# A change to a kernel

A Trainium2 kernel in Tile for eight cores. Each change is traced through the code before it is run; then its result is given, and at the end why.

## The inputs

From the reference program:

~~~python
kernel_name = 'mk_perceiver_d1_seqx_r8_101271'
~~~

The reference program's inputs, by name, type and shape, before any split over the cores:

~~~text
x: bfloat16 [2, 128, 256]
ctx_2048: bfloat16 [2, 2048, 256]
L0_xattn_Wq: bfloat16 [256, 256]
L0_xattn_Wk: bfloat16 [256, 256]
L0_xattn_Wv: bfloat16 [256, 256]
L0_attn_W_qkv: bfloat16 [256, 768]
L0_attn_b_qkv: bfloat16 [768]
L0_attn_W_out: bfloat16 [256, 256]
L0_attn_b_out: bfloat16 [256]
L0_ffn_gate_w: bfloat16 [64, 256]
L0_ffn_w_gate_up: bfloat16 [64, 352, 256]
L0_ffn_w_down: bfloat16 [64, 256, 176]
L0_ffn_ws_gate_up: bfloat16 [704, 256]
L0_ffn_ws_down: bfloat16 [256, 352]
~~~

## The kernel

This version passes the check below.

~~~python
import math
import concourse.bass as bass
from concourse import mybir
from concourse.bass import MemoryType
from concourse.masks import make_identity
from contextlib import ExitStack
BF = mybir.dt.bfloat16
F32 = mybir.dt.float32
ACT = mybir.ActivationFunctionType
ALU = mybir.AluOpType
AX = mybir.AxisListType
ET = mybir.EngineType
HG = ("core_b", "hbm")
ALL8 = ("core_a", "core_b", "hbm")
def input_shard_spec():
    return {
        "x": ("core_a", None, None),
        "ctx_2048": ("core_a", None, None),
        "L0_xattn_Wk": (HG, None),
        "L0_xattn_Wv": (HG, None),
        "L0_attn_W_qkv": (None, HG),
        "L0_attn_b_qkv": (HG,),
        "L0_ffn_w_gate_up": (ALL8, None, None),
        "L0_ffn_w_down": (ALL8, None, None),
        "L0_ffn_ws_down": (None, ALL8),
    }
def bc(ap, axis, n):
    ap = ap.unsqueeze(axis)
    shape = list(ap.shape)
    shape[axis] = n
    return ap.to_broadcast(shape)
def kernel(tc, ins, outs):
    with ExitStack() as es:
        _kernel(tc, ins, outs, es)
def _kernel(tc, ins, outs, es):
    nc = tc.nc
    full = lambda h: h[tuple(slice(None) for _ in h.shape)]
    ins = {n: full(h) for n, h in ins.items()}
    out = full(outs[0])
    x_d, ctx_d = ins["x"], ins["ctx_2048"]
    groups = [list(range(8))]
    cst = es.enter_context(tc.tile_pool(name="cst", bufs=1))
    wrk = es.enter_context(tc.tile_pool(name="wrk", bufs=2))
    region = tc.manual_schedule(engines={ET.PE, ET.Activation, ET.DVE, ET.SP, ET.Pool})
    region.__enter__()
    xs = cst.tile([128, 256], BF, name="xs")
    wkv = cst.tile([128, 2, 128], BF, name="wkv")
    wq = cst.tile([128, 2, 256], BF, name="wq")
    ctx = cst.tile([128, 16, 256], BF, name="ctx")
    starts, chunks = [0, 2, 4, 8, 12], [2, 2, 4, 4, 4]
    def load_ctx(c):
        s, n = starts[c], chunks[c]
        nc.sync.dma_start(
            out=ctx[:, s : s + n, :],
            in_=ctx_d[0, s * 128 : (s + n) * 128, :].rearrange("(p n) d -> p n d", n=n),
        )
    nc.scalar.dma_start(out=wq[:], in_=ins["L0_xattn_Wq"].rearrange("(o p) d -> p o d", p=128))
    nc.scalar.preload_act_table_set("natural_log_exp_and_others")
    nc.sync.dma_start(out=xs[:], in_=x_d[0])
    load_ctx(0)
    nc.sync.dma_start(out=wkv[:, 0, :], in_=ins["L0_xattn_Wk"].rearrange("r (h d) -> (r h) d", h=2))
    nc.sync.dma_start(out=wkv[:, 1, :], in_=ins["L0_xattn_Wv"].rearrange("r (h d) -> (r h) d", h=2))
    for c in range(1, 5):
        load_ctx(c)
    ps = es.enter_context(tc.tile_pool(name="ps", bufs=1, space=MemoryType.PSUM))
    cnt = [0, 0, 0]
    def bk(b, shape, dt=F32):
        cnt[0] += 1
        return ps.tile(shape, dt, name=f"b{b}_{cnt[0]}", offset=2048 * b, bufs=1)
    def ps_s():
        cnt[1] += 1
        return bk(2 * ((cnt[1] + 1) % 2), [128, 2, 512])
    def ps_tr(shape, dt=BF):
        cnt[2] += 1
        return bk(4 + cnt[2] % 2, shape, dt)
    def ps_pj(shape):
        return bk(6, shape)
    ones = cst.tile([128, 128], BF, name="ones")
    nc.vector.memset(ones[:], 1.0)
    eps5 = cst.tile([128, 1], F32, name="eps5")
    nc.vector.memset(eps5[:], 1e-5)
    eps6 = cst.tile([128, 1], F32, name="eps6")
    nc.vector.memset(eps6[:], 1e-6)
    pid = nc.vector.partition_id()
    grp = pid % 4
    bat = pid // 4
    idf = cst.tile([128, 128], F32, name="idf")
    make_identity(nc, idf[:])
    idb = cst.tile([128, 128], BF, name="idb")
    nc.vector.tensor_copy(idb[:], idf[:])
    acc = bk(7, [128, 2, 128])
    def warm(n):
        for _ in range(n):
            nc.tensor.matmul(
                acc[:, 0, :], lhsT=ones[:], rhs=ones[:], start=True, stop=True, skip_group_check=True
            )
    warm(22)
    wgu_d = ins["L0_ffn_w_gate_up"]
    gu = cst.tile([128, 2, 11, 256], BF, name="gu")
    wd = cst.tile([128, 2, 8, 176], BF, name="wd")
    wqkv = cst.tile([128, 2, 192], BF, name="wqkv")
    wout = cst.tile([64, 4, 256], BF, name="wout")
    bout = cst.tile([128, 256], BF, name="bout")
    bqkv = cst.tile([128, 192], BF, name="bqkv")
    gw = cst.tile([64, 256], BF, name="gw")
    sgu = cst.tile([44, 2, 256], BF, name="sgu")
    sd = cst.tile([128, 2, 44], BF, name="sd")
    nc.sync.dma_start(out=wqkv[:], in_=ins["L0_attn_W_qkv"].rearrange("(k p) n -> p k n", p=128))
    for s in range(2):
        nc.sync.dma_start(
            out=gu[:, s], in_=wgu_d[:, s * 176 : (s + 1) * 176, :].rearrange("e (j i) d -> e j i d", i=11)
        )
    nc.sync.dma_start(out=wout[:], in_=ins["L0_attn_W_out"].rearrange("(g p) n -> p g n", p=64))
    nc.sync.dma_start(out=bqkv[:], in_=ins["L0_attn_b_qkv"].partition_broadcast(128))
    nc.sync.dma_start(out=bout[:], in_=ins["L0_attn_b_out"].partition_broadcast(128))
    nc.sync.dma_start(out=gw[:], in_=ins["L0_ffn_gate_w"])
    for hh in range(2):
        nc.sync.dma_start(
            out=wd[:, hh], in_=ins["L0_ffn_w_down"][:, hh * 128 : (hh + 1) * 128, :].rearrange("e p f -> p e f")
        )
    wsg = ins["L0_ffn_ws_gate_up"].rearrange("(s f) d -> f s d", s=2)
    nc.sync.dma_start(out=sgu[:], in_=wsg[bass.ds(nc.sync.partition_id() * 44, 44), :, :])
    nc.sync.dma_start(out=sd[:], in_=ins["L0_ffn_ws_down"].rearrange("(k p) f -> p k f", p=128))
    vaug = cst.tile([128, 16, 8, 32], BF, name="vaug")
    for v in range(4):
        nc.gpsimd.memset(vaug[:, 4 * v : 4 * v + 4, :, 8:9], 1.0)
    qz = cst.tile([128, 4, 512], BF, name="qz")
    nc.gpsimd.memset(qz[:], 0.0)
    vs = cst.tile([128, 4, 17], BF, name="vs")
    mpad = cst.tile([128, 4, 32], BF, name="mpad")
    qk = cst.tile([128, 2, 4, 32], BF, name="qk")
    wc = cst.tile([128, 2, 192], BF, name="wc")
    qh = cst.tile([128, 544], BF, name="qh")
    nc.vector.memset(qh[:], 0.0)
    st1 = wrk.tile([128, 6], F32, name="st1")
    mv1 = wrk.tile([128, 2], F32, name="mv1")
    nc.vector.bn_stats(st1[:], xs[:])
    nc.vector.bn_aggr(mv1[:], st1[:])
    xc = wrk.tile([128, 256], BF, name="xc")
    nc.vector.tensor_scalar(xc[:], xs[:], mv1[:, 0:1], None, op0=ALU.subtract)
    epsq = wrk.tile([128, 1], F32, name="epsq")
    def cp(eng, o, i):
        nc.vector.tensor_copy(o, i) if eng == "v" else nc.scalar.copy(o, i)
    kT = cst.tile([128, 8, 128], BF, name="kT")
    U = [dict() for _ in range(5)]
    def stepA(u, eng="v"):
        s, n = starts[u], chunks[u]
        ptr = ps_tr([128, n, 2, 128])
        for t in range(n):
            for k in range(2):
                nc.tensor.transpose(ptr[:, t, k, :], ctx[:, s + t, k * 128 : (k + 1) * 128], idb[:])
        cT = wrk.tile([128, 4, 2, 128], BF, name="cT")
        nc.vector.tensor_copy(cT[:, 0:n], ptr[:])
        U[u]["cT"] = cT
    def stepB(u, pk):
        n, cT = chunks[u], U[u]["cT"]
        for t in range(n):
            for k in range(2):
                nc.tensor.matmul(pk[:, t, :], lhsT=cT[:, t, k, :], rhs=wkvT[:, k, :], start=(k == 0), stop=(k == 1))
        U[u]["pk"] = pk
    def kview(t, n, s):
        return t.rearrange("p n (h d s) -> p (n h) d s", h=8, s=2)[:, :, :, s]
    def stepB2(u):
        n = chunks[u]
        kv = wrk.tile([128, 4, 128], BF, name="kv")
        nc.vector.tensor_copy(kv[:, 0:n], U[u]["pk"][:, 0:n])
        U[u]["kv"] = kv
    def stepC(u):
        s, n = starts[u], chunks[u]
        kv = U[u]["kv"][:, 0:n]
        ksq = wrk.tile([128, 32, 8], F32, name="ksq")
        nc.gpsimd.tensor_tensor(ksq[:, 0 : 8 * n], kview(kv, n, 0), kview(kv, n, 0), op=ALU.mult)
        nc.gpsimd.tensor_copy(vaug[:, s : s + n, :, 0:8].rearrange("p n h d -> p (n h) d"), kview(kv, n, 1))
        U[u]["ksq"] = ksq
    def stepD(u):
        n = chunks[u]
        ssk = wrk.tile([128, 32], F32, name="ssk", bufs=5)
        nc.vector.tensor_reduce(ssk[:, 0 : 8 * n], U[u]["ksq"][:, 0 : 8 * n], axis=AX.X, op=ALU.add)
        U[u]["ssk"] = ssk
    def stepE(u):
        m = 8 * chunks[u]
        lnk = wrk.tile([128, 32], F32, name="lnk")
        nc.scalar.activation(lnk[:, 0:m], U[u]["ssk"][:, 0:m], ACT.Ln, bias=eps6[:], scale=0.125)
        rk = wrk.tile([128, 32], F32, name="rk", bufs=5)
        nc.scalar.activation(rk[:, 0:m], lnk[:, 0:m], ACT.Exp, scale=-0.5)
        U[u]["rk"] = rk
    def stepF(u, src):
        m = 8 * chunks[u]
        kh = wrk.tile([128, 32, 8], BF, name="kh", bufs=5)
        nc.vector.tensor_tensor(kh[:, 0:m], src, bc(U[u]["rk"][:, 0:m], 2, 8), op=ALU.mult)
        U[u]["kh"] = kh
    def stepG(u):
        s, n = starts[u], chunks[u]
        pkt = ps_tr([128, n // 2, 128])
        khf = U[u]["kh"][:].rearrange("p a d -> p (a d)")
        for t in range(n // 2):
            nc.tensor.transpose(pkt[:, t, :], khf[:, t * 128 : (t + 1) * 128], idb[:])
        nc.vector.tensor_copy(kT[:, s // 2 : (s + n) // 2, :], pkt[:])
    def lnk(u):
        m = 8 * chunks[u]
        U[u]["lnk"] = wrk.tile([128, 32], F32, name="lnk")
        nc.scalar.activation(U[u]["lnk"][:, 0:m], U[u]["ssk"][:, 0:m], ACT.Ln, bias=eps6[:], scale=0.125)
    def rk(u):
        m = 8 * chunks[u]
        U[u]["rk"] = wrk.tile([128, 32], F32, name="rk", bufs=5)
        nc.scalar.activation(U[u]["rk"][:, 0:m], U[u]["lnk"][:, 0:m], ACT.Exp, scale=-0.5)
    wqT = cst.tile([128, 2, 2, 32], BF, name="wqT")
    pwq = bk(0, [128, 4, 128], BF)
    for k in range(2):
        for o in range(2):
            nc.tensor.transpose(pwq[:, 2 * k + o, :], wq[:, o, k * 128 : (k + 1) * 128], idb[:])
    pxc = bk(1, [128, 2, 128], BF)
    for k in range(2):
        nc.tensor.transpose(pxc[:, k, :], xc[:, k * 128 : (k + 1) * 128], idb[:])
    p = bk(4, [128, 2, 128], BF)
    for v in range(2):
        nc.tensor.transpose(p[:, v, :], wkv[:, v, :], idb[:])
    nc.vector.tensor_copy(wqT[:].rearrange("p k o c -> p (k o) c"), pwq[:, :, bass.ds(grp * 32, 32)])
    nc.vector.tensor_scalar(epsq[:], mv1[:, 1:2], 1e-5, 1e-6, op0=ALU.add, op1=ALU.mult)
    xcT = cst.tile([128, 2, 128], BF, name="xcT")
    nc.vector.tensor_copy(xcT[:], pxc[:])
    wkvT = cst.tile([128, 2, 128], BF, name="wkvT")
    nc.scalar.copy(wkvT[:].rearrange("p k (v r) -> p v r k", v=2), p[:].rearrange("p v (r k) -> p v r k", k=2))
    stepA(0)
    pq = bk(1, [128, 64])
    for k in range(2):
        nc.tensor.matmul(
            pq[:], lhsT=xcT[:, k, :], rhs=wqT[:, k].rearrange("p o c -> p (o c)"), start=(k == 0), stop=(k == 1)
        )
    sq = wrk.tile([128, 64], F32, name="sq")
    nc.scalar.activation(sq[:], pq[:], ACT.Square)
    ssq = wrk.tile([128, 8], F32, name="ssq")
    nc.vector.tensor_reduce(ssq[:], sq[:].rearrange("p (h d) -> p h d", d=8), axis=AX.X, op=ALU.add)
    lnq = wrk.tile([128, 8], F32, name="lnq")
    nc.scalar.activation(lnq[:], ssq[:], ACT.Ln, bias=epsq[:], scale=0.125)
    rq = wrk.tile([128, 8], F32, name="rq")
    stepA(1)
    pk0 = bk(2, [128, 2, 128])
    stepB(0, pk0)
    pk1 = bk(6, [128, 2, 128])
    stepB(1, pk1)
    def ksqa(u, pk):
        ksq_ = wrk.tile([128, 32, 8], F32, name="ksq")
        nc.scalar.activation(ksq_[:, 0:16], kview(pk[:], 2, 0), ACT.Square)
        U[u]["ksq"] = ksq_
    ksqa(0, pk0)
    nc.scalar.activation(rq[:], lnq[:], ACT.Exp, scale=-0.5)
    ksqa(1, pk1)
    stepD(0)
    lnk(0)
    for c in range(2):
        nc.vector.tensor_tensor(
            qh[:].rearrange("p (h x) -> p h x", x=136)[:, :, 64 * c : 64 * c + 64].rearrange(
                "p h (o y) -> p o h y", o=2
            )[:, :, :, 0:8],
            pq[:].rearrange("p (o h d) -> p o h d", o=2, d=8),
            bc(rq[:].rearrange("p (o h) -> p o h", o=2), 3, 8), op=ALU.mult,
        )
    pqT = [bk(0, [128, 2, 128], BF), bk(3, [128, 2, 128], BF)]
    for c in range(4):
        nc.tensor.transpose(pqT[c // 2][:, c % 2, :], qh[:, 128 * c : 128 * c + 128], idb[:])
    ptr2 = ps_tr([128, 4, 2, 128])
    for i in range(4):
        for k in range(2):
            nc.tensor.transpose(ptr2[:, i, k, :], ctx[:, 4 + i, k * 128 : (k + 1) * 128], idb[:])
    stepD(1)
    rk(0)
    lnk(1)
    qbd = cst.tile([128, 4, 128], BF, name="qbd")
    qbdf = qbd[:].rearrange("p h q -> p (h q)")
    stepF(0, kview(pk0[:], 2, 0))
    nc.scalar.copy(qbd[:, 2:4], pqT[1][:])
    nc.vector.tensor_copy(qbd[:, 0:2], pqT[0][:])
    rk(1)
    pkt0 = bk(1, [128, 128], BF)
    nc.tensor.transpose(pkt0[:], U[0]["kh"][:].rearrange("p a d -> p (a d)")[:, 0:128], idb[:])
    nc.vector.tensor_copy(kT[:, 0, :], pkt0[:])
    nc.scalar.copy(vaug[:, 0:2, :, 0:8].rearrange("p n h d -> p (n h) d"), kview(pk0[:], 2, 1))
    stepF(1, kview(pk1[:], 2, 0))
    U[2]["cT"] = wrk.tile([128, 4, 2, 128], BF, name="cT")
    nc.vector.tensor_copy(U[2]["cT"][:, 0:2], ptr2[:, 0:2])
    nc.scalar.copy(vaug[:, 2:4, :, 0:8].rearrange("p n h d -> p (n h) d"), kview(pk1[:], 2, 1))
    nc.vector.tensor_copy(U[2]["cT"][:, 2:4], ptr2[:, 2:4])
    sps, pts = {}, {}
    def S(t):
        sp = ps_s()
        for j in range(2):
            r = 64 * (t % 2) + 32 * j
            if t < 5 or t in (8, 12):
                nc.tensor.matmul(
                    sp[:, j, :], lhsT=kT[r : r + 32, t // 2, :], rhs=qbdf[r : r + 32, :], start=True, stop=True,
                    tile_position=(r, 0),
                )
            else:
                nc.tensor.matmul(sp[:, j, :], lhsT=kT[:, t // 2, :], rhs=qz[:, r // 32, :], start=True, stop=True)
        sps[t] = sp
    def E(t):
        pt = wrk.tile([128, 2, 4, 128], BF, name="p", bufs=4)
        nc.scalar.activation(pt[:].rearrange("p j h q -> p j (h q)"), sps[t][:], ACT.Exp, scale=float(8 ** -0.5))
        pts[t] = pt
    pv = acc[:, 0, 0:72].rearrange("p (j h d) -> p j h d", j=2, h=4)
    def PV(t):
        for j in range(2):
            for h in range(4):
                nc.tensor.matmul(
                    pv[:, j, h, :], lhsT=pts[t][:, j, h, :], rhs=vaug[:, t, 4 * j + h, 0:9],
                    start=(t == 0 and j == 0 and h == 0), stop=(t == 15), skip_group_check=True,
                )
    guT = cst.tile([128, 2, 2, 11, 128], BF, name="guT")
    wdT = cst.tile([128, 12, 256], BF, name="wdT")
    sguT = cst.tile([128, 2, 2, 128], BF, name="sguT")
    gwT = cst.tile([128, 2, 64], BF, name="gwT")
    wdf = wd[:].rearrange("p h e f -> p h (e f)")
    def trG(s, i0, n, eng):
        p = ps_tr([128, 2, 4, 128])
        for k in range(2):
            for i in range(n):
                nc.tensor.transpose(p[:, k, i, :], gu[:, s, i0 + i, k * 128 : (k + 1) * 128], idb[:])
        cp(eng, guT[:, s, :, i0 : i0 + n, :], p[:, :, 0:n, :])
    held = []
    def trD(i0, n, eng):
        p = ps_tr([128, n, 2, 128])
        for i in range(n):
            for k in range(2):
                nc.tensor.transpose(p[:, i, k, :], wdf[:, k, i0 + i :: 11], idb[:])
        held.append((wdT[:, i0 : i0 + n, :].rearrange("p i (k h) -> p i k h", k=2), p))
        if eng:
            trD_evac(eng)
    def trD_evac(eng):
        o, p = held.pop()
        cp(eng, o, p[:])
    def trS(p):
        psg = p[:, 0:176].rearrange("p (s k f) -> p s k f", s=2, k=2)
        for s in range(2):
            for k in range(2):
                nc.tensor.transpose(psg[:, s, k, :], sgu[:, s, k * 128 : (k + 1) * 128], idb[0:44, 0:44])
        psd = p[0:44, 256:512].rearrange("p (k h) -> p k h", k=2)
        for k in range(2):
            nc.tensor.transpose(psd[:, k, :], sd[:, k, :], idb[:])
        pgw = p[:, 512:640].rearrange("p (k e) -> p k e", k=2)
        for k in range(2):
            nc.tensor.transpose(pgw[:, k, :], gw[:, k * 128 : (k + 1) * 128], idb[0:64, 0:64])
        nc.scalar.copy(sguT[:, :, :, 0:44], psg)
        nc.scalar.copy(wdT[0:44, 11, :].rearrange("p (k h) -> p k h", k=2), psd)
        nc.scalar.copy(gwT[:], pgw)
    def prep(u, step):
        if step == "A":
            stepA(u)
        elif step == "B":
            pk = ps_pj([128, chunks[u], 128])
            stepB(u, pk)
        elif step == "B2":
            stepB2(u)
            stepC(u)
        elif step == "D":
            stepD(u)
        elif step == "E":
            stepE(u)
        elif step == "F":
            stepF(u, kview(U[u]["kv"][:, 0 : chunks[u]], chunks[u], 0))
        elif step == "G":
            stepG(u)
    x1 = cst.tile([128, 8, 64], BF, name="x1")
    def stepAh(u, h, part="pv"):
        s = starts[u] + 2 * h
        if "p" in part:
            ptr = U[u][f"ptr{h}"] = ps_tr([128, 2, 2, 128])
            for t in range(2):
                for k in range(2):
                    nc.tensor.transpose(ptr[:, t, k, :], ctx[:, s + t, k * 128 : (k + 1) * 128], idb[:])
        if "v" in part:
            if h == 0:
                U[u]["cT"] = wrk.tile([128, 4, 2, 128], BF, name="cT")
            nc.vector.tensor_copy(U[u]["cT"][:, 2 * h : 2 * h + 2], U[u][f"ptr{h}"][:])
    def stepBh(u, h):
        if h == 0:
            U[u]["pk"] = bk(6, [128, 4, 128])
        pk, cT = U[u]["pk"], U[u]["cT"]
        for t in (2 * h, 2 * h + 1):
            for k in range(2):
                nc.tensor.matmul(pk[:, t, :], lhsT=cT[:, t, k, :], rhs=wkvT[:, k, :], start=(k == 0), stop=(k == 1))
    def stepV(u, eng):
        s, n = starts[u], chunks[u]
        eng.tensor_copy(
            vaug[:, s : s + n, :, 0:8].rearrange("p n h d -> p (n h) d"), kview(U[u]["kv"][:, 0:n], n, 1)
        )
    def stepC2(u):
        n = chunks[u]
        ksq = wrk.tile([128, 32, 8], F32, name="ksq")
        k_ = kview(U[u]["kv"][:, 0:n], n, 0)
        nc.vector.tensor_tensor(ksq[:, 0 : 8 * n], k_, k_, op=ALU.mult)
        U[u]["ksq"] = ksq
        stepV(u, nc.gpsimd)
    gq = []
    for s_ in range(2):
        for i in range(11):
            gq.append((s_, i))
    def trW(n, eng="v"):
        blks = [gq.pop(0) for _ in range(n)]
        p = ps_tr([128, n, 2, 128])
        for a, (s, i) in enumerate(blks):
            for k in range(2):
                nc.tensor.transpose(p[:, a, k, :], gu[:, s, i, k * 128 : (k + 1) * 128], idb[:])
        if all(b[0] == blks[0][0] for b in blks):
            s, i = blks[0]
            cp(eng, guT[:, s, :, i : i + n, :].rearrange("p k i c -> p i k c"), p[:])
        else:
            for a, (s, i) in enumerate(blks):
                cp(eng, guT[:, s, :, i, :], p[:, a])
    S(0)
    S(1)
    stepG(1)
    U[2]["pk"] = bk(6, [128, 4, 128])
    stepB(2, U[2]["pk"])
    stepAh(3, 0, "p")
    stepAh(3, 1, "p")
    for v in range(4):
        nc.gpsimd.tensor_copy(qz[32 * v : 32 * v + 32, v, :], qbdf[32 * v : 32 * v + 32, :])
    region.__exit__(None, None, None)
    nc.gpsimd.memset(sguT[:], 0.0)
    nc.gpsimd.memset(wdT[:, 11, :], 0.0)
    es.enter_context(tc.manual_schedule(engines={ET.PE, ET.Activation, ET.DVE, ET.SP}))
    def ksqr(u):
        ksq = wrk.tile([128, 32, 8], F32, name="ksq")
        U[u]["kk"] = kk = wrk.tile([128, 32, 8], BF, name="kk")
        nc.vector.tensor_copy(kk[:], kview(U[u]["pk"][:], 4, 0))
        nc.vector.tensor_tensor(ksq[:], kk[:], kk[:], op=ALU.mult)
        U[u]["ksq"] = ksq
        stepD(u)
    def vcopy(u):
        s = starts[u]
        nc.vector.tensor_copy(
            vaug[:, s : s + 4, :, 0:8].rearrange("p n h d -> p (n h) d"), kview(U[u]["pk"][:], 4, 1)
        )
    def sq2():
        ksqr(2)
        stepAh(3, 0, "v")
        vcopy(2)
    ksq4 = lambda: ksqr(4)
    v4 = lambda: vcopy(4)
    def slotF(u):
        stepF(u, kview(U[u]["kv"][:], 4, 0))
    def kvsq(u):
        stepB2(u)
        stepC2(u)
        stepD(u)
    def warm6(n):
        w6 = bk(6, [128, 128])
        for _ in range(n):
            nc.tensor.matmul(w6[:], lhsT=ones[:], rhs=ones[:], start=True, stop=True)
    def trWp(n):
        s, i = gq[0]
        for _ in range(n):
            gq.pop(0)
        p = ps_tr([128, n, 2, 128])
        for a in range(n):
            for k in range(2):
                nc.tensor.transpose(p[:, a, k, :], gu[:, s, i + a, k * 128 : (k + 1) * 128], idb[:])
        return lambda: nc.vector.tensor_copy(guT[:, s, :, i : i + n, :].rearrange("p k i c -> p i k c"), p[:])
    later = []
    pre = {
        10: lambda: (stepG(4), v4()),
    }
    post = {
        0: lambda: sq2(),
        1: lambda: (stepE(2), stepF(2, U[2]["kk"][:]), stepBh(3, 0), stepAh(3, 1, "v"), stepG(2), stepBh(3, 1)),
        2: lambda: kvsq(3),
        4: lambda: later.append(trWp(2)),
        3: lambda: (stepAh(4, 0), stepAh(4, 1)),
        5: lambda: (stepE(3), slotF(3), later.pop()(), stepG(3), stepBh(4, 0)),
        6: lambda: (stepBh(4, 1), ksq4()),
        7: lambda: (trW(2), trW(1)),
        9: lambda: (stepE(4), stepF(4, U[4]["kk"][:]), trW(1)),
        12: lambda: (trW(1), center(), consts()),
        15: lambda: None,
    }
    for t in (10, 11, 13, 14):
        post[t] = lambda: trW(1)
    dr = es.enter_context(tc.tile_pool(name="dr", bufs=1, space=MemoryType.DRAM))
    def norm_check():
        z = wrk.tile([128, 136], F32, name="z")
        c = 0
        for s_, r_, m in [(U[u]["ssk"], U[u]["rk"], 8 * chunks[u]) for u in range(5)] + [(ssq, rq, 8)]:
            nc.gpsimd.tensor_tensor(z[:, c : c + m], s_[:, 0:m], r_[:, 0:m], op=ALU.mult)
            nc.gpsimd.tensor_tensor(z[:, c : c + m], z[:, c : c + m], r_[:, 0:m], op=ALU.mult)
            c += m
        nc.gpsimd.tensor_scalar(z[:], z[:], 16.0, None, op0=ALU.is_gt)
        nc.gpsimd.tensor_tensor(z[:, 0:8], z[:, 0:8], z[:, 128:136], op=ALU.add)
        for m in (64, 32, 16, 8, 4, 2, 1):
            nc.gpsimd.tensor_tensor(z[:, 0:m], z[:, 0:m], z[:, m : 2 * m], op=ALU.add)
        zm = wrk.tile([1, 1], F32, name="zm")
        nc.gpsimd.tensor_reduce(zm[:], z[:, 0:1], axis=AX.C, op=ALU.add)
        bad = wrk.tile([1, 1], mybir.dt.int32, name="bad")
        nc.gpsimd.tensor_scalar(bad[:], zm[:, 0:1], 0.0, None, op0=ALU.is_gt)
        return nc.values_load(bad[:], engines=[ET.Pool], min_val=0, max_val=1)
    xown = cst.tile([128, 2, 32], BF, name="xown")
    selx = cst.tile([128, 16], BF, name="selx")
    def center():
        pw = bk(6, [128, 192])
        for k in range(2):
            nc.tensor.matmul(pw[:], lhsT=ones[:], rhs=wp[:, k].rearrange("p s c -> p (s c)"), start=(k == 0), stop=(k == 1))
        nc.vector.scalar_tensor_tensor(
            wc[:], bc(pw[:], 1, 2), -1.0 / 256, wp[:].rearrange("p k s c -> p k (s c)"), op0=ALU.mult, op1=ALU.add
        )
    def consts():
        for s in range(3):
            nc.vector.tensor_copy(
                bq[:, s].rearrange("p (h d) -> p h d", h=4),
                bqkv[:].rearrange("p (h c) -> p h c", h=4)[:, :, 16 * s : 16 * s + 16],
            )
        nc.vector.tensor_copy(selx[:], idb[:, bass.ds(pid * 16, 16)])
        nc.vector.tensor_copy(xown[:], xs[:].rearrange("p (j c) -> p j c", j=2)[:, :, bass.ds(grp * 32, 32)])
        with nc.allow_low_precision(reason="0/1 mask"):
            nc.vector.tensor_reduce(selr[:], idf[:].rearrange("p (r a) -> p a r", r=8), axis=AX.X, op=ALU.add)
    wp = cst.tile([128, 2, 3, 64], BF, name="wp")
    bq = cst.tile([128, 3, 64], BF, name="bq")
    selr = cst.tile([128, 16], BF, name="selr")
    for t in range(16):
        E(t)
        if t in pre:
            pre[t]()
        if t + 2 < 16:
            S(t + 2)
        PV(t)
        if t in post:
            post[t]()
        if t == 10:
            cc1_ctx = tc.collective(replica_groups=groups, shared_outs=[x1[:]], sems=1)
            cc1 = cc1_ctx.__enter__()
            for s in range(3):
                for k in range(2):
                    nc.gpsimd.tensor_copy(
                        wp[:, k, s].rearrange("p (h d) -> p h d", h=4),
                        wqkv[:, k].rearrange("p (h c) -> p h c", h=4)[:, :, 16 * s : 16 * s + 16],
                    )
            unsafe = norm_check()
            nc.gpsimd.memset(vs[:], 1.0)
            nc.gpsimd.memset(mpad[:], 0.0)
            nc.gpsimd.memset(qk[:], 0.0)
    def max_attention():
        g = nc.gpsimd
        qd = dr.tile([64, 128], BF, name="qd")
        md = dr.tile([8, 16, 128], F32, name="md")
        me = dr.tile([8, 128], F32, name="me")
        nd = dr.tile([8, 9, 128], F32, name="nd")
        for o in range(2):
            for h in range(4):
                r = 32 * o + 8 * h
                g.dma_start(out=qd[r : r + 8, :], in_=qbd[r : r + 8, h, :])
        qB = cst.tile([128, 64, 128], BF, name="qB")
        g.dma_start(out=qB[:].rearrange("p c q -> p (c q)"), in_=qd[:].flatten().partition_broadcast(128))
        kall = cst.tile([128, 16, 8, 8], BF, name="kall")
        for u in range(5):
            s, n = starts[u], chunks[u]
            g.tensor_copy(kall[:, s : s + n], U[u]["kh"][:, 0 : 8 * n].rearrange("p (t h) d -> p t h d", h=8))
        base = cst.tile([128, 1], F32, name="base")
        g.memset(base[:], math.exp(8 ** -0.5))
        pr = cst.tile([128, 5, 16, 128], F32, name="pr")
        m1 = cst.tile([1, 128], F32, name="m1")
        mb = cst.tile([128, 128], F32, name="mb")
        n1 = cst.tile([1, 9, 128], F32, name="n1")
        sc, m16 = pr[:, 4], pr[0:16, 0]
        for h in range(8):
            for e in range(2):
                g.tensor_tensor(
                    pr[:, 0:4], bc(kall[:, :, h, 4 * e : 4 * e + 4].rearrange("p t d -> p d t"), 3, 128),
                    bc(qB[:, 8 * h + 4 * e : 8 * h + 4 * e + 4, :], 2, 16), op=ALU.mult,
                )
                g.tensor_tensor(pr[:, 0:2], pr[:, 0:2], pr[:, 2:4], op=ALU.add)
                if e:
                    g.tensor_tensor(sc, sc, pr[:, 0], op=ALU.add)
                    g.tensor_tensor(sc, sc, pr[:, 1], op=ALU.add)
                else:
                    g.tensor_tensor(sc, pr[:, 0], pr[:, 1], op=ALU.add)
            g.tensor_reduce(m16[0:1], sc, axis=AX.C, op=ALU.max)
            g.dma_start(out=md[h : h + 1], in_=m16[0:1])
            g.dma_start(out=m16[:, 0, :], in_=md[h])
            g.tensor_reduce(m1[:], m16[:, 0, :], axis=AX.C, op=ALU.max)
            g.dma_start(out=me[h : h + 1, :], in_=m1[:])
            g.dma_start(out=mb[:], in_=me[h, :].partition_broadcast(128))
            g.tensor_tensor(sc, sc, bc(mb[:], 1, 16), op=ALU.subtract)
            scf = sc.rearrange("p t q -> p (t q)")
            g.tensor_tensor(scf, base[:].to_broadcast([128, 2048]), scf, op=ALU.pow)
            for e in range(2):
                g.tensor_tensor(
                    pr[:, 0:4], bc(vaug[:, :, h, 4 * e : 4 * e + 4].rearrange("p t d -> p d t"), 3, 128),
                    bc(sc, 1, 4), op=ALU.mult,
                )
                w = 4 + e
                for n in (8, 4, 2, 1):
                    g.tensor_tensor(pr[:, 0:w, 0:n], pr[:, 0:w, 0:n], pr[:, 0:w, n : 2 * n], op=ALU.add)
                g.tensor_reduce(n1[:, 4 * e : 4 * e + w], pr[:, 0:w, 0], axis=AX.C, op=ALU.add)
            g.dma_start(out=nd[h : h + 1], in_=n1[:])
        num = cst.tile([128, 8, 9], F32, name="num")
        g.dma_start(out=num[:], in_=nd[:].rearrange("h d q -> q h d"))
        neg = cst.tile([128, 1], F32, name="neg")
        g.memset(neg[:], -1.0)
        g.tensor_tensor(num[:, :, 8], num[:, :, 8], neg[:].to_broadcast([128, 8]), op=ALU.pow)
        g.tensor_tensor(num[:, :, 0:8], num[:, :, 0:8], bc(num[:, :, 8], 2, 8), op=ALU.mult)
        g.tensor_tensor(
            mine[:].rearrange("p j (h d) -> p j h d", d=8), num[:, :, 0:8].rearrange("p (j h) d -> p j h d", j=2),
            xown[:].rearrange("p j (h d) -> p j h d", d=8), op=ALU.add,
        )
    def warmb(b, n):
        t = bk(b, [128, 128])
        for _ in range(n):
            nc.tensor.matmul(t[:], lhsT=ones[:], rhs=ones[:], start=True, stop=True)
    rden = wrk.tile([128, 2, 4], F32, name="rden")
    nc.vector.reciprocal(rden[:], pv[:, :, :, 8])
    o1 = wrk.tile([128, 2, 4, 8], F32, name="o1")
    nc.vector.tensor_tensor(
        o1[:].rearrange("p j h d -> p (j h) d"), pv[:, :, :, 0:8].rearrange("p j h d -> p (j h) d"),
        bc(rden[:].rearrange("p j h -> p (j h)"), 2, 8), op=ALU.mult,
    )
    mine = wrk.tile([128, 2, 32], BF, name="mine")
    nc.vector.tensor_tensor(
        mine[:], o1[:].rearrange("p j h d -> p j (h d)"),
        xown[:], op=ALU.add,
    )
    with tc.If(unsafe != 0):
        max_attention()
    (recv,) = cc1.sems
    inc = cc1.remote_dma_broadcast_einops(
        x1[:], mine[:].rearrange("p j c -> p (j c)"), remote_sem=recv, repeat="R p f -> S p R f"
    )
    cc1.wait_inc(recv, inc, acquire=[x1[:]])
    cc1_ctx.__exit__(None, None, None)
    banks = [4, 5, 6, 0, 1, 2, 3, 4, 5]
    def trans(blk, n, bank, eng):
        p = bk(bank, [128, n, 2, 128], BF)
        for a in range(n):
            for k in range(2):
                nc.tensor.transpose(p[:, a, k, :], blk(a, k), idb[:])
        return p
    def late_gu(bank, eng):
        s = gq[0][0]
        blks = [gq.pop(0) for _ in range(min(2, len([g for g in gq if g[0] == s])))]
        n, i = len(blks), blks[0][1]
        p = trans(lambda a, k: gu[:, s, i + a, k * 128 : (k + 1) * 128], n, bank, eng)
        cp(eng, guT[:, s, :, i : i + n, :].rearrange("p k i c -> p i k c"), p[:])
    def late_wd(i0, n, bank, eng):
        p = trans(lambda a, k: wdf[:, k, i0 + a :: 11], n, bank, eng)
        cp(eng, wdT[:, i0 : i0 + n, :].rearrange("p i (k h) -> p i k h", k=2), p[:])
    late = []
    late_gu(4, "s")
    late_gu(5, "v")
    late_gu(6, "s")
    late_gu(0, "v")
    late_gu(1, "s")
    late_gu(2, "v")
    late_wd(0, 2, 4, "s")
    assert not gq
    warmb(7, 5)
    at = cst.tile([64, 8, 128], BF, name="at")
    cc2_ctx = tc.collective(replica_groups=groups, shared_outs=[at[:]], sems=1)
    cc2 = cc2_ctx.__enter__()
    def rstd_of(var, name):
        ln = wrk.tile([128, 1], F32, name="ln_" + name)
        nc.scalar.activation(ln[:], var, ACT.Ln, bias=eps5[:])
        r = wrk.tile([128, 1], F32, name="r_" + name)
        nc.scalar.activation(r[:], ln[:], ACT.Exp, scale=-0.5)
        return r
    x1o = x1[:, bass.ds(bat * 4, 4), :]
    x1c = wrk.tile([128, 256], BF, name="x1c")
    nc.vector.tensor_copy(
        x1c[:].rearrange("p (j g c) -> p g j c", j=2, g=4), x1o.rearrange("p g (j c) -> p g j c", j=2)
    )
    p = bk(6, [128, 2, 128], BF)
    for k in range(2):
        nc.tensor.transpose(p[:, k, :], x1c[:, k * 128 : (k + 1) * 128], idb[:])
    st2 = wrk.tile([128, 6], F32, name="st2")
    nc.vector.bn_stats(st2[:], x1c[:])
    mv2 = wrk.tile([128, 2], F32, name="mv2")
    x1T = wrk.tile([128, 2, 128], BF, name="x1T")
    nc.vector.tensor_copy(x1T[:], p[:])
    nc.vector.bn_aggr(mv2[:], st2[:])
    r2 = rstd_of(mv2[:, 1:2], "2")
    warmb(7, 5)
    pp = bk(4, [128, 192])
    for k in range(2):
        nc.tensor.matmul(pp[:], lhsT=x1T[:, k, :], rhs=wc[:, k, :], start=(k == 0), stop=(k == 1))
    nc.vector.scalar_tensor_tensor(
        qk[:].rearrange("p s h c -> p (s h) c")[:, :, 0:16], pp[:, 0:128].rearrange("p (h d) -> p h d", d=16), r2[:],
        bq[:, 0:2].rearrange("p s (h d) -> p (s h) d", d=16), op0=ALU.mult, op1=ALU.add,
    )
    warmb(7, 12)
    qkT = wrk.tile([128, 2, 128], BF, name="qkT")
    for s in range(2):
        pt_ = bk(5 + s, [128, 128], BF)
        nc.tensor.transpose(pt_[:], qk[:, s].rearrange("p h c -> p (h c)"), idb[:])
        cp("vs"[s], qkT[:, s, :], pt_[:])
    warmb(7, 7)
    qsT, ksT = qkT[:, 0, :], qkT[:, 1, :]
    nc.vector.scalar_tensor_tensor(
        vs[:, :, 0:16], pp[:, 128:192].rearrange("p (h d) -> p h d", d=16), r2[:],
        bq[:, 2].rearrange("p (h d) -> p h d", d=16), op0=ALU.mult, op1=ALU.add,
    )
    sq_, ss = [], []
    for hp in range(2):
        s = bk(2 * hp, [128, 2, 512])
        sq_.append(s)
        for u in range(2):
            r = 32 * (2 * hp + u)
            nc.tensor.matmul(s[:, u, 0:128], lhsT=qsT[r : r + 16, :], rhs=ksT[r : r + 16, :], start=True, stop=True, tile_position=(r, 0))
    for hp in range(2):
        nc.vector.tensor_reduce(mpad[:, 2 * hp : 2 * hp + 2, 0:1], sq_[hp][:, :, 0:128], axis=AX.X, op=ALU.max, negate=True)
    for hp in range(2):
        s = bk(4 + 2 * hp, [128, 2, 512])
        ss.append(s)
        for u in range(2):
            r = 32 * (2 * hp + u)
            nc.tensor.matmul(s[:, u, 0:128], lhsT=ksT[r : r + 16, :], rhs=qsT[r : r + 16, :], start=True, stop=False, tile_position=(r, 0))
    mTs = []
    for hp in range(2):
        pm = bk(hp, [64, 128], BF)
        nc.tensor.transpose(pm[:], mpad[:, 2 * hp : 2 * hp + 2].rearrange("p h c -> p (h c)"), idb[:])
        mT = wrk.tile([64, 128], BF, name=f"mT{hp}")
        cp("sv"[hp], mT[:], pm[:])
        mTs.append(mT)
    px = [bk(2, [128, 256]), bk(3, [128, 256])]
    def px_init(b):
        nc.tensor.matmul(
            px[b][:], lhsT=idb[:], rhs=x1[:, 4 * b : 4 * b + 4, :].rearrange("p g (j c) -> p j g c", j=2),
            start=True, stop=False,
        )
        nc.tensor.matmul(px[b][:], lhsT=idb[:], rhs=bout[:], start=False, stop=False)
    pt = wrk.tile([128, 4, 128], BF, name="pt")
    for hp in range(2):
        for u in range(2):
            nc.tensor.matmul(
                ss[hp][:, u, 0:128], lhsT=ones[32 * u : 32 * u + 1, :], rhs=mTs[hp][32 * u : 32 * u + 1, :],
                start=False, stop=True, tile_position=(32 * u, 0),
            )
        nc.scalar.activation(pt[:, 2 * hp : 2 * hp + 2, :], ss[hp][:, :, 0:128], ACT.Exp, scale=0.25)
    px_init(0)
    pa = bk(0, [128, 4, 17])
    for h in range(4):
        nc.tensor.matmul(pa[:, h, :], lhsT=pt[:, h, :], rhs=vs[:, h, :], start=True, stop=True)
    px_init(1)
    rs = wrk.tile([128, 4], F32, name="rs")
    nc.vector.reciprocal(rs[:], pa[:, :, 16])
    ao = wrk.tile([128, 4, 16], BF, name="ao")
    nc.vector.tensor_tensor(ao[:], pa[:, :, 0:16], bc(rs[:], 2, 16), op=ALU.mult)
    pao = bk(6, [64, 128], BF)
    nc.tensor.transpose(pao[:], ao[:].rearrange("p h d -> p (h d)"), idb[:])
    mine2 = wrk.tile([64, 128], BF, name="mine2")
    nc.vector.tensor_copy(mine2[:], pao[:])
    (recv,) = cc2.sems
    inc = cc2.remote_dma_broadcast_einops(at[:], mine2[:], remote_sem=recv, repeat="R p f -> S p R f")
    cc2.wait_inc(recv, inc, acquire=[at[:]])
    cc2_ctx.__exit__(None, None, None)
    late_wd(2, 3, 4, "v")
    late_wd(5, 3, 5, "s")
    late_wd(8, 3, 6, "v")
    trS(bk(7, [128, 1024], BF))
    rv = cst.tile([128, 512], BF, name="rv")
    cc3_ctx = tc.collective(replica_groups=groups, shared_outs=[rv[:]], sems=1)
    cc3 = cc3_ctx.__enter__()
    for b in range(2):
        for g in range(4):
            nc.tensor.matmul(px[b][:], lhsT=at[:, 4 * b + g, :], rhs=wout[:, g, :], start=False, stop=(g == 3))
    xT = cst.tile([128, 2, 256], BF, name="xT")
    mv3 = cst.tile([128, 2, 2], F32, name="mv3")
    xn3 = cst.tile([128, 2, 256], BF, name="xn3")
    r3 = []
    for b in range(2):
        st3 = wrk.tile([128, 6], F32, name="st3")
        nc.vector.bn_stats(st3[:], px[b][:])
        nc.vector.bn_aggr(mv3[:, b, :], st3[:])
        r3.append(rstd_of(mv3[:, b, 1:2], "3"))
    nc.scalar.preload_act_table_set("silu_and_others")
    for b in range(2):
        nc.vector.tensor_scalar(
            xn3[:, b, :], px[b][:], mv3[:, b, 0:1], r3[b][:], op0=ALU.subtract, op1=ALU.mult
        )
    x2 = cst.tile([128, 2, 256], F32, name="x2")
    for b in range(2):
        nc.scalar.copy(x2[:, b, :], px[b][:])
    pl = [bk(0, [128, 64]), bk(1, [128, 64])]
    warmb(1, 18)
    for b in range(2):
        pxt = bk(6 + b, [128, 2, 128], BF)
        for k in range(2):
            nc.tensor.transpose(pxt[:, k, :], xn3[:, b, k * 128 : (k + 1) * 128], idb[:])
        nc.vector.tensor_copy(xT[:, :, b * 128 : (b + 1) * 128], pxt[:])
        if b == 0:
            warmb(1, 3)
    def PL(b):
        for k in range(2):
            nc.tensor.matmul(
                pl[b][:], lhsT=xT[:, k, b * 128 : (b + 1) * 128], rhs=gwT[:, k, :], start=(k == 0), stop=(k == 1)
            )
    top = wrk.tile([128, 2, 8], F32, name="top")
    ntop = wrk.tile([128, 2], F32, name="ntop")
    th = wrk.tile([128, 2, 64], F32, name="th")
    ex = wrk.tile([128, 2, 64], F32, name="ex")
    s64 = wrk.tile([128, 2], F32, name="s64")
    s6 = wrk.tile([128, 2], F32, name="s6")
    w = wrk.tile([128, 2, 64], F32, name="w")
    hall = cst.tile([128, 12, 256], BF, name="hall")
    gus, sgs = {}, {}
    pairs = [[11, 0], [1, 2], [3, 4], [5, 6], [7, 8], [9, 10]]
    def GU(n, bs=slice(0, 256), gs=(0, 1)):
        if n not in gus:
            gus[n] = bk([4, 6, 2][n % 3], [128, 2, 2, 256])
        for g in gs:
            for a, i in enumerate(pairs[n]):
                for k in range(2):
                    lhsT = guT[:, g, k, i, :] if i < 11 else sguT[:, g, k, :]
                    nc.tensor.matmul(gus[n][:, g, a, bs], lhsT=lhsT, rhs=xT[:, k, bs], start=(k == 0), stop=(k == 1))
    def SI(n):
        sgs[n] = wrk.tile([128, 2, 256], BF, name="sg", bufs=3)
        nc.scalar.activation(sgs[n][:], gus[n][:, 0], ACT.Silu)
    us = {}
    def CU(n):
        us[n] = wrk.tile([128, 2, 256], BF, name="u", bufs=3)
        nc.scalar.copy(us[n][:], gus[n][:, 1])
    def HU(n):
        i = pairs[n][0]
        if n:
            nc.vector.tensor_tensor(hall[:, i : i + 2, :], sgs[n][:], us[n][:], op=ALU.mult)
        else:
            for a, i in enumerate(pairs[0]):
                nc.vector.tensor_tensor(hall[:, i, :], sgs[0][:, a], us[0][:, a], op=ALU.mult)
    def HC(n):
        i, q = (pairs[n][0], 2) if n else (0, 1)
        nc.vector.tensor_tensor(hall[:, i : i + q, :], hall[:, i : i + q, :], bc(comb[:], 1, q), op=ALU.mult)
    PL(0)
    GU(0, slice(0, 128), (0,))
    PL(1)
    GU(0, slice(0, 128), (1,))
    GU(0, slice(128, 256))
    for b in range(2):
        nc.vector.max(top[:, b, :], pl[b][:])
    nc.vector.tensor_scalar(ntop[:], top[:, :, 0], -0.5, None, op0=ALU.mult)
    for b in range(2):
        nc.scalar.activation(th[:, b, :], pl[b][:], ACT.Tanh, bias=ntop[:, b : b + 1], scale=0.5)
    ys_ = []
    def DN(n):
        for i, b in [(i, b) for i in pairs[n] for b in range(2)] if n < 5 else [(i, b) for b in range(2) for i in pairs[n]]:
                nc.tensor.matmul(
                    ys_[b][:], lhsT=hall[:, i, b * 128 : (b + 1) * 128], rhs=wdT[:, i, :],
                    start=(i == 11), stop=(i == 10),
                )
    nth = wrk.tile([128, 2, 64], F32, name="nth")
    nc.vector.tensor_scalar(nth[:], th[:], -1.0, 1.0, op0=ALU.mult, op1=ALU.add)
    nc.vector.reciprocal(nth[:], nth[:])
    for b in range(2):
        nc.vector.scalar_tensor_tensor(
            ex[:, b, :], th[:, b, :], 1.0, nth[:, b, :], op0=ALU.add, op1=ALU.mult, accum_out=s64[:, b : b + 1]
        )
    for b in range(2):
        nc.vector.scalar_tensor_tensor(
            w[:, b, :], pl[b][:], top[:, b, 5:6], ex[:, b, :], op0=ALU.is_ge, op1=ALU.mult, accum_out=s6[:, b : b + 1]
        )
    den = wrk.tile([128, 2], F32, name="den")
    nc.vector.scalar_tensor_tensor(den[:], s64[:], 1e-20, s6[:], op0=ALU.mult, op1=ALU.add)
    rd = wrk.tile([128, 2], F32, name="rd")
    nc.vector.reciprocal(rd[:], den[:])
    cmb = wrk.tile([128, 2, 8, 16], BF, name="cmb")
    for b in range(2):
        nc.vector.tensor_scalar(
            cmb[:, b], bc(w[:, b, bass.ds(pid * 8, 8)], 2, 16), rd[:, b : b + 1], None, op0=ALU.mult
        )
    comb = cst.tile([128, 256], BF, name="comb")
    for n in range(4):
        if n:
            GU(n)
        SI(n)
        CU(n)
    pc = bk(1, [128, 2, 128], BF)
    for b in range(2):
        nc.tensor.transpose(pc[:, b, :], cmb[:, b].rearrange("p e j -> p (e j)"), idb[:])
    HU(0)
    nc.vector.tensor_copy(comb[:], pc[:].rearrange("p b t -> p (b t)"))
    HC(0)
    for n in range(4, 6):
        GU(n)
        SI(n)
        CU(n)
    for n in range(1, 6):
        HU(n)
        HC(n)
    ys_ += [bk(0, [128, 256]), bk(1, [128, 256])]
    for n in range(6):
        DN(n)
    ys = wrk.tile([128, 2, 256], BF, name="ys")
    nc.vector.tensor_copy(ys[:, 0], ys_[0][:])
    nc.scalar.copy(ys[:, 1], ys_[1][:])
    (recv,) = cc3.sems
    inc = cc3.remote_dma_broadcast_einops(
        rv[:], ys[:].rearrange("p b h -> p (b h)"), remote_sem=recv, rearrange="R (S a) c -> S (R a) c", sizes={"a": 16}
    )
    x2s = cst.tile([128, 2, 2, 256], BF, name="x2s")
    nc.gpsimd.tensor_copy(x2s[:, 0], x2[:])
    nc.gpsimd.tensor_tensor(x2s[:, 1], x2[:], x2s[:, 0], op=ALU.subtract)
    cc3.wait_inc(recv, inc, acquire=[rv[:]])
    cc3_ctx.__exit__(None, None, None)
    fin = cst.tile([128, 512], BF, name="fin")
    cc4_ctx = tc.collective(replica_groups=groups, shared_outs=[fin[:]], sems=1)
    cc4 = cc4_ctx.__enter__()
    pr = [bk(4, [16, 256]), bk(5, [16, 256])]
    for b in range(2):
        for v in range(2):
            nc.tensor.matmul(pr[b][:], lhsT=selx[:], rhs=x2s[:, v, b, :], start=(v == 0), stop=False)
    warmb(2, 8)
    rsum = wrk.tile([16, 512], BF, name="rsum")
    for b in range(2):
        nc.tensor.matmul(pr[b][:], lhsT=selr[:], rhs=rv[:, 256 * b : 256 * b + 256], start=False, stop=True)
        cp("vs"[b], rsum[:, 256 * b : 256 * b + 256], pr[b][:])
    (recv,) = cc4.sems
    inc = cc4.remote_dma_broadcast_einops(fin[:], rsum[:], remote_sem=recv, repeat="R a c -> S (R a) c")
    cc4.wait_inc(recv, inc, acquire=[fin[:]])
    cc4_ctx.__exit__(None, None, None)
    nc.sync.dma_start(out=out.rearrange("b p h -> p b h"), in_=fin[:].rearrange("p (b h) -> p b h", b=2))
~~~

## The check

Each version is built for the chip and then run in the instruction-level simulator with its race detector on. The run must end, and the outputs must be finite and agree with the reference within bounds. A version can fail by a data race, a semaphore race, a deadlock, NaN or inf, wrong values, a read of memory that it has not written, or a refusal by the build. The simulator fills memory that was never written with NaN and refuses most reads of bytes that still belong to an earlier tile. Tile gives a tile its slot at its first write; tiles of one tag take their slots in the order in which the code first writes them, while other ready work may be reordered; a deadlock over slots is found when the kernel is built.

## Change 1, to the kernel above

~~~diff
--- before.py
+++ after.py
@@ -259,10 +259,10 @@
     pqT = [bk(0, [128, 2, 128], BF), bk(3, [128, 2, 128], BF)]
     for c in range(4):
         nc.tensor.transpose(pqT[c // 2][:, c % 2, :], qh[:, 128 * c : 128 * c + 128], idb[:])
-    ptr2 = ps_tr([128, 4, 2, 128])
+    ptr2 = [ps_tr([128, 2, 2, 128]) for _ in range(2)]
     for i in range(4):
         for k in range(2):
-            nc.tensor.transpose(ptr2[:, i, k, :], ctx[:, 4 + i, k * 128 : (k + 1) * 128], idb[:])
+            nc.tensor.transpose(ptr2[i // 2][:, i % 2, k, :], ctx[:, 4 + i, k * 128 : (k + 1) * 128], idb[:])
     stepD(1)
     rk(0)
     lnk(1)
@@ -276,11 +276,11 @@
     nc.tensor.transpose(pkt0[:], U[0]["kh"][:].rearrange("p a d -> p (a d)")[:, 0:128], idb[:])
     nc.vector.tensor_copy(kT[:, 0, :], pkt0[:])
     nc.scalar.copy(vaug[:, 0:2, :, 0:8].rearrange("p n h d -> p (n h) d"), kview(pk0[:], 2, 1))
+    U[2]["cT"] = wrk.tile([128, 4, 2, 128], BF, name="cT")
+    nc.vector.tensor_copy(U[2]["cT"][:, 0:2], ptr2[0][:])
+    nc.scalar.copy(U[2]["cT"][:, 2:4], ptr2[1][:])
     stepF(1, kview(pk1[:], 2, 0))
-    U[2]["cT"] = wrk.tile([128, 4, 2, 128], BF, name="cT")
-    nc.vector.tensor_copy(U[2]["cT"][:, 0:2], ptr2[:, 0:2])
     nc.scalar.copy(vaug[:, 2:4, :, 0:8].rearrange("p n h d -> p (n h) d"), kview(pk1[:], 2, 1))
-    nc.vector.tensor_copy(U[2]["cT"][:, 2:4], ptr2[:, 2:4])
     sps, pts = {}, {}
     def S(t):
         sp = ps_s()
@@ -374,7 +374,7 @@
             nc.vector.tensor_copy(U[u]["cT"][:, 2 * h : 2 * h + 2], U[u][f"ptr{h}"][:])
     def stepBh(u, h):
         if h == 0:
-            U[u]["pk"] = bk(6, [128, 4, 128])
+            U[u]["pk"] = bk(6, [128, 4, 128]) if u == 4 else ps_tr([128, 4, 128], F32)
         pk, cT = U[u]["pk"], U[u]["cT"]
         for t in (2 * h, 2 * h + 1):
             for k in range(2):
@@ -386,7 +386,7 @@
         )
     def stepC2(u):
         n = chunks[u]
-        ksq = wrk.tile([128, 32, 8], F32, name="ksq")
+        ksq = wrk.tile([128, 32, 8], BF, name="ksqb")
         k_ = kview(U[u]["kv"][:, 0:n], n, 0)
         nc.vector.tensor_tensor(ksq[:, 0 : 8 * n], k_, k_, op=ALU.mult)
         U[u]["ksq"] = ksq
@@ -408,10 +408,10 @@
             for a, (s, i) in enumerate(blks):
                 cp(eng, guT[:, s, :, i, :], p[:, a])
     S(0)
+    U[2]["pk"] = bk(6, [128, 4, 128])
+    stepB(2, U[2]["pk"])
     S(1)
     stepG(1)
-    U[2]["pk"] = bk(6, [128, 4, 128])
-    stepB(2, U[2]["pk"])
     stepAh(3, 0, "p")
     stepAh(3, 1, "p")
     for v in range(4):
@@ -421,7 +421,7 @@
     nc.gpsimd.memset(wdT[:, 11, :], 0.0)
     es.enter_context(tc.manual_schedule(engines={ET.PE, ET.Activation, ET.DVE, ET.SP}))
     def ksqr(u):
-        ksq = wrk.tile([128, 32, 8], F32, name="ksq")
+        ksq = wrk.tile([128, 32, 8], BF, name="ksqb")
         U[u]["kk"] = kk = wrk.tile([128, 32, 8], BF, name="kk")
         nc.vector.tensor_copy(kk[:], kview(U[u]["pk"][:], 4, 0))
         nc.vector.tensor_tensor(ksq[:], kk[:], kk[:], op=ALU.mult)
@@ -435,7 +435,7 @@
     def sq2():
         ksqr(2)
         stepAh(3, 0, "v")
-        vcopy(2)
+        stepAh(3, 1, "v")
     ksq4 = lambda: ksqr(4)
     v4 = lambda: vcopy(4)
     def slotF(u):
@@ -463,7 +463,7 @@
     }
     post = {
         0: lambda: sq2(),
-        1: lambda: (stepE(2), stepF(2, U[2]["kk"][:]), stepBh(3, 0), stepAh(3, 1, "v"), stepG(2), stepBh(3, 1)),
+        1: lambda: (stepE(2), stepF(2, U[2]["kk"][:]), stepBh(3, 0), stepG(2), vcopy(2), stepBh(3, 1)),
         2: lambda: kvsq(3),
         4: lambda: later.append(trWp(2)),
         3: lambda: (stepAh(4, 0), stepAh(4, 1)),
~~~

### Trace

1. The hunks in order.
 - `ptr2` becomes a list of two `ps_tr([128, 2, 2, 128])` tiles, two draws of `cnt[2]` instead of one, indexed `[i // 2][:, i % 2, k, :]`.
 - The `cT` tile of unit 2 and its copies move ahead of `stepF(1, ...)`. The second half is now `nc.scalar.copy`.
 - `stepBh` takes bank 6 only for u == 4. Unit 3 draws `ps_tr([128, 4, 128], F32)`.
 - `stepC2` and `ksqr` use a BF tile of the new tag `ksqb`.
 - `stepB(2)` moves between `S(0)` and `S(1)`.
 - `sq2` evacuates both halves of unit 3 and loses `vcopy(2)`.
 - `post[1]` loses `stepAh(3, 1, "v")` and gains `vcopy(2)` after `stepG(2)`.

2. Bank rotation, `bk(4 + cnt[2] % 2, ...)`. Draws: stepA(0)=1, bank 5; stepA(1)=2, bank 4; ptr2[0]=3, bank 5; ptr2[1]=4, bank 4; stepG(1)=5, bank 5; stepAh(3,0)=6, bank 4; stepAh(3,1)=7, bank 5; the unit 3 `pk`=8, bank 4; stepG(2)=9, bank 5; stepAh(4,0)=10, bank 4; stepAh(4,1)=11, bank 5; trWp=12, bank 4; stepG(3)=13, bank 5. The old count had stepG(2)=7, so two draws were added and the parity from stepG(2) onward is unchanged.

3. Sizes. A ptr2 half is 2*2*128*2 = 1024 bytes. The new `pk` is 4*128*4 = 2048 bytes, exactly one bank. Call `ps_tr(shape, dt=BF)` receives F32 in position two, which suits a matmul output. Each matmul writes 128 columns inside one bank.

4. Does ptr2[1] find bank 4 free? Its previous holder is the stepA(1) tile, whose reader `nc.vector.tensor_copy(cT[:, 0:n], ptr[:])` is emitted well before. Bank 5 for ptr2[0] has stepA(0)'s copy before it. For i = 0..3 the transposes hit [0][:,0], [0][:,1], [1][:,0], [1][:,1]; the copies put them in cT 0:2 and 2:4. Index order matches `ctx[:, 4 + i]`.

5. Is the scalar copy legal and ordered? ScalarE reads PSUM and writes SBUF; both are allowed. DVE reads bank 5 while ACT reads bank 4, and the Trainium skill's PSUM page makes only same bank and quadrant accesses collide. The two writers fill disjoint parts of cT, and `stepB(2)` depends on both through tracked accesses.

6. The slot of cT, `bufs=2`: units 0 and 1 hold the slots. Unit 2 needs unit 0's, whose last reader `stepB(0, pk0)` is earlier on PE. Unit 3 in `post[0]` needs unit 1's, read by `stepB(1, pk1)`. Unit 4 in `post[3]` needs `stepB(2)`, emitted before the loop. No owner is released by later code.

7. `stepB(2)` before `S(1)`: bank 6 belonged to pk1, read by `ksqa(1, pk1)`, `stepF(1, ...)` and the ACT copy to `vaug[:, 2:4]`. All are emitted before `S(0)`. Could PE and ACT block each other? ACT's `E(0)` comes later and needs only `S(0)`, while the pk1 copy needs only work emitted before `S(0)`. `S(0)` takes banks 0-1 (pqT[0], pkt0, pq), `S(1)` takes banks 2-3 (pk0, pqT[1]), and those readers are also earlier. That closes the moved block.

8. stepG(1), bank 5, waits for the ptr2[0] copy; stepAh(3,0,"p"), bank 4, waits for ptr2[1]'s ACT copy; stepAh(3,1,"p"), bank 5, waits for stepG(1)'s kT copy. In the code that copy comes before everything of `post[0]`. `S(2)` reads kT[:, 1], written by that same copy.

9. Loop t=0: DVE runs `ksqr(2)` on pk of unit 2, stepD, then both unit 3 cT copies. At t=1 PE issues `stepBh(3, 0)`: bank 4 is free after stepAh(3,0,"v"). `stepG(2)` takes bank 5, freed by stepAh(3,1,"v"), which is the evacuation moved into `sq2`. Had it stayed after stepG(2), the wait would close a cycle; the line `stepAh(3, 1, "v")` in `sq2` prevents that.

10. `stepBh(3, 1)` adds t=2,3 to the bank 4 tile. The bank's groups follow one another, k=0 with start and k=1 with stop, in disjoint columns. A later start clears bits, not data, as the PSUM page states, so finished sums stand. The interleaved transposes are in bank 5.

11. t=2: `kvsq(3)` copies pk to kv, the only reader of bank 4. t=3: stepAh(4,0) reuses bank 4 after it. t=4: trWp takes bank 4 after stepAh(4,0)'s copy. t=5: `later.pop()()` evacuates it, stepG(3) uses bank 5, and `stepBh(4, 0)` takes bank 6. Bank 6's old owner, unit 2's pk, had its last read in `vcopy(2)` at t=1.

12. Is `vcopy(2)` too late? It writes vaug 4..7, first read by `PV(4)`. It is emitted at t=1, so the order holds. kT for unit 2 is written at t=1, and `S(4)` is emitted at t=2. Last trips: unit 4 keeps bank 6 until `v4()` in `pre[10]`; `center()` takes it at t=12.

13. `ksqb`: units 2, 3, 4 share two slots; unit 4's first write follows stepD(2). The reduce writes `ssk`, F32, from BF input, so the accumulation output is not narrow. Growth is 2*512 bytes; small. `kk` and `kv` are already BF.

14. Accuracy: each square is rounded by about 2^-9 relative, summed over eight terms and then raised to -0.5, an error below the BF rounding of kh itself. `norm_check` computes ssk*rk*rk, near 8 at most, from the same ssk, against 16; no branch flips.

15. No fault was found. The riskiest access is unit 3's `pk` in bank 4 of the transpose rotation; it is closed by both evacuations in `sq2` before it and by stepB2's copy before stepAh(4,0). The forecast is a pass; the remaining doubt is the BF squares against an unseen tolerance.

Verdict before the run: it passes the check (chance of passing: 90 in 100).

### Result

The version passed the check.

## Why change 1 passed

A near version deadlocked:

~~~text
concourse.bass_interp.DeadlockException: Deadlock detected!
Tile b6_23_392 (needed by I-393, InstMatmult from kernel.py::381) is waiting for a slot of tag 'offset=12288 bytes=2048 bufs=1 align_bytes=32' of pool 'ps' (bufs=1); all of that tag's slots are held by b6_16_310.
If the tiles on a line above must be live at the same time, raise bufs= for their tag or give some of them another tag.
If tiles on the same bytes must be live at the same time, give one of them other bytes, for example with offset= or a larger ring window.
Core 0, ins I-394, InstMatmult from kernel.py::381 deadlocked waiting for instruction I-393, InstMatmult from kernel.py::381 to start in instruction I-394
[cut]
~~~

From that version to this one:

~~~diff
--- before.py
+++ after.py
@@ -375,5 +375,5 @@
     def stepBh(u, h):
         if h == 0:
-            U[u]["pk"] = bk(6, [128, 4, 128])
+            U[u]["pk"] = bk(6, [128, 4, 128]) if u == 4 else ps_tr([128, 4, 128], F32)
         pk, cT = U[u]["pk"], U[u]["cT"]
         for t in (2 * h, 2 * h + 1):
~~~

The weak place is `post[1]`, `(stepE(2), stepF(2, U[2]["kk"][:]), stepBh(3, 0), stepG(2), vcopy(2), stepBh(3, 1))`. Unit 2's `pk` sits in bank 6, and its last reader is now `vcopy(2)`, behind `stepG(2)`'s DVE copy. That copy needs PE transposes issued after `stepBh(3, 0)`. If unit 3's `pk` also took bank 6, PE would stop at `stepBh(3, 0)` until `vcopy(2)`, while DVE stood at the `kT` copy waiting for PE.

The near version has that line, `bk(6, [128, 4, 128])`, and deadlocked: `b6_23_392`, needed by I-393, waits for the slot held by `b6_16_310`. Counting `bk` calls gives 16 for unit 2's `pk` and 23 for unit 3's, so the code confirms the pair.

Here `ps_tr([128, 4, 128], F32)` gives unit 3 draw 8, bank 4, whose previous tile is emptied by `stepAh(3, 0, "v")` in `sq2`. `stepG(2)` draws 9, bank 5, emptied by `stepAh(3, 1, "v")`, also in `sq2`. No PE step up to `stepG(2)` needs `vcopy(2)` first; `PV(4)`, which reads `vaug` 4 at t=4, and `stepBh(4, 0)`, the next use of bank 6, both come after `stepG(2)` on PE.

In the kernel before change 1, bank 6 served both units safely because `vcopy(2)` stood in `sq2`. The deciding rule, in-order engine queues plus one slot per bank, comes from the code and the message.

The trace in hindsight. The forecast was right. Steps 2 and 9 decided it: draw 8 puts unit 3's `pk` in bank 4, free after `stepAh(3,0,"v")`. Step 9 is false in "Had it stayed after stepG(2)": the removed `stepAh(3, 1, "v")` stood before `stepG(2)`, after `stepBh(3, 0)`, and there its DVE copy precedes the `kT` copy, so no cycle would close. The cycle that threatened was bank 6 through `vcopy(2)`. Step 12 asked whether `vcopy(2)` is late only for `PV(4)`, and the trace never said why unit 3 must leave bank 6. The pass settles the doubt about the BF squares for this check only; a chip was not run.

To carry over. When the last read of a PSUM bank is moved behind a step that needs the tensor engine, check that no earlier matmul in that engine's order is waiting for the same bank.
